# A change to a kernel

A Trainium2 kernel in raw Bass. Each change is traced through the code before it is run; then its result is given, and at the end why.

## The inputs

From the reference program:

~~~python
kernel_name = 'mk_flamingo_gated_d1_seqx_r8_214b67'
~~~

The reference program's inputs, by name, type and shape:

~~~text
x: float32 [32, 64, 256]
ctx_2048: float32 [32, 64, 256]
g_xattn: float32 [1]
g_ffn: float32 [1]
L0_xattn_Wq: float32 [512, 64]
L0_xattn_Wkv: float32 [1024, 64]
L0_xattn_Wout: float32 [64, 512]
L0_xattn_bout: float32 [64]
L0_ffn_gate_w: float32 [8, 256]
L0_ffn_w1: float32 [8, 128, 256]
L0_ffn_w2: float32 [8, 256, 128]
L0_ffn_w3: float32 [8, 128, 256]
L0_ffn_ws1: float32 [128, 256]
L0_ffn_ws2: float32 [256, 128]
L0_ffn_ws3: float32 [128, 256]
~~~

## The kernel

This version passes the check below. Parts that the changes do not touch are left out, as marked.

~~~python
from contextlib import ExitStack
import numpy as np
import concourse.bass as bass
from concourse import mybir
F32 = mybir.dt.float32
F32R = mybir.dt.float32r
ALU = mybir.AluOpType
ACT = mybir.ActivationFunctionType
AX = mybir.AxisListType
P = 128
B, C, N = 32, 64, 256
HEADS, DH = 8, 64
E_ROUTED, INTER = 8, 128
EXPERTS = E_ROUTED + 1
D = N
PAIRS = B // 2
JB = N // P
DB = D // P
# ... lines 19 to 23 left out
EARLY = PAIRS - 2
W_COLS = 2 * DB * INTER + D
RING = ["G0", "G1", "S0", "G2", "S1", "G3", "S2", "S3", "S4", "S5", "S6", "S7"]
BANKS = 3
RN = len(RING)
K_ID, K_HEAD, K_FOLD, K_DEN, K_RANK, K_LOW, K_PAIR = 0, 128, 136, 200, 328, 336, 337
K_KEPT = K_PAIR
K_COLS = K_PAIR + HEADS * P
def constants():
    k = np.zeros((P, K_COLS), np.float32)
    k[:, K_ID:K_ID + P] = np.eye(P)
# ... lines 35 to 41 left out
    for use in range(4):
        at = K_DEN + 32 * use
        k[:, at + use] = k[:, at + use + 4] = 1
        if use == 0:
# ... lines 46 to 48 left out
    k[:, K_RANK:K_RANK + E_ROUTED] = E_ROUTED - np.arange(E_ROUTED)
    return k
def need(eng, sem, value):
    if not isinstance(value, int) or value > 0:
        eng.wait_ge(sem, value)
def build(nc, x, ctx_in, g_xattn, g_ffn, wq, wk, wv, woT, bout, gateT, w_all, consts, out):
    with ExitStack() as stack:
# ... lines 56 to 59 left out
        def sem(name):
            return stack.enter_context(nc.semaphore(name))
        kst = sb("kst", [P, K_KEPT])
# ... lines 63 to 70 left out
        hgf = sb("hgf", [P, 1])
        minus_half = sb("minus_half", [P, 1])
        eps = sb("eps", [P, 1])
        gate_t = sb("gate_t", [P, DB, E_ROUTED])
# ... lines 75 to 77 left out
        x1 = sb("x1", [P, PAIRS, D])
# ... lines 79 to 82 left out
        xn2 = sb("xn2", [P, D])
        xt = sb("xt", [P, DB, P])
        xth = sb("xth", [P, DB, B * C], F32R)
        xtl = sb("xtl", [P, DB, B * C], F32R)
        logit = sb("logit", [P, PAIRS, E_ROUTED])
        top = sb("top", [P, PAIRS])
        score = sb("score", [P, PAIRS, E_ROUTED])
        left = sb("left", [P, PAIRS, E_ROUTED])
        hit = sb("hit", [P, PAIRS, E_ROUTED])
        pick = sb("pick", [P, PAIRS, E_ROUTED])
        comb = sb("comb", [P, PAIRS, EXPERTS])
# ... lines 94 to 119 left out
        ps = [bank(f"ps{t}") for t in range(BANKS)]
        pt = [bank("pt0"), bank("pt1")]
        po, pz, pm = bank("po"), bank("pz"), bank("pm")
        th, hs, g = ([ex[h].rearrange("p b i -> p (b i)") for h in hs_] for hs_ in ((0, 1), (2, 3), (4, 5, 6, 7)))
        gh, gl = ([t[:, JB * r:JB * r + 2, :].rearrange("p h j -> p (h j)") for r in range(4)] for t in (ghl[0], ghs[0]))
        y_banks = [(ps[2], po), (pz, pm)]
# ... lines 126 to 138 left out
        bn_done = sem("bn_done")
# ... lines 140 to 147 left out
        ring_filled = sem("ring_filled")
        u_filled = sem("u_filled")
        gh_done = sem("gh_done")
        gs_done = sem("gs_done")
        gl_done = sem("gl_done")
        u_done = sem("u_done")
        max_done = sem("max_done")
        mt_filled = sem("mt_filled")
        mt_done = sem("mt_done")
        st_done = sem("st_done")
        exp_done = sem("exp_done")
        av_done = sem("av_done")
        z_done = sem("z_done")
        os_done = sem("os_done")
        recip_done = sem("recip_done")
        rzh_done = sem("rzh_done")
        rzc_done = sem("rzc_done")
        ez_done = sem("ez_done")
        rb_done = sem("rb_done")
        mul_done = sem("mul_done")
        add_done = sem("add_done")
        sum_done = sem("sum_done")
        y_done = sem("y_done")
        xr_done = sem("xr_done")
        res_done = sem("res_done")
        bnt_done = sem("bnt_done")
        statt_done = sem("statt_done")
        vet_done = sem("vet_done")
        rstdt_done = sem("rstdt_done")
        xn2_done = sem("xn2_done")
        tr_done = sem("tr_done")
        xt_done = sem("xt_done")
        xth_done = sem("xth_done")
        xtl_done = sem("xtl_done")
        lg_filled = sem("lg_filled")
        lg_done = sem("lg_done")
        wh_done = sem("wh_done")
        wl_done = sem("wl_done")
        rt_done = sem("rt_done")
        left_done = sem("left_done")
        rexp_done = sem("rexp_done")
        shared_done = sem("shared_done")
        hu_filled = sem("hu_filled")
        th_done = sem("th_done")
        hs_done = sem("hs_done")
        g_done = sem("g_done")
        ghi_done = sem("ghi_done")
        glo_done = sem("glo_done")
        y2_filled = sem("y2_filled")
        y2_done = sem("y2_done")
        out_done = sem("out_done")
        def body_loop(eng, step, finish):
            step(0, 0)
            step(0, 1)
            with eng.Fori(1, PAIRS - 1) as it:
                step(it, 0)
                step(it, 1)
            step(PAIRS - 1, 0)
            step(PAIRS - 1, 1)
            finish()
        def known(v, limit):
            return not isinstance(v, int) or v < limit
        def w1_of(w, m, db):
            return w[:, (m * DB + db) * INTER:(m * DB + db + 1) * INTER]
        def w2_of(w):
            return w[:, 2 * DB * INTER:]
        def expert_loop(eng, unit):
            steps = (EXPERTS - 1) // 2
            with eng.Fori(0, steps - 1) as it:
                for j in range(2 * CHUNKS):
                    unit(CHUNKS + 2 * CHUNKS * it + j, j, it)
            for j in range(2 * CHUNKS):
                unit(CHUNKS + 2 * CHUNKS * (steps - 1) + j, j, steps - 1)
        block = stack.enter_context(nc.Block())
        @block.sync
        def _(sp):
            def load(b, q, b_after):
                need(sp, xn_done, b_after)
                for r in (0, C):
                    sp.dma_start(raw_x[q][r:r + C, :], x[bass.ds(b, 1), :, :].rearrange("o c n -> (o c) n")).then_inc(x_in[q], 16)
                need(sp, cl_done, b_after)
                for r in (0, C):
                    sp.dma_start(raw_c[q][r:r + C, :], ctx_in[bass.ds(b, 1), :, :].rearrange("o c n -> (o c) n")).then_inc(c_in[q], 16)
# ... lines 231 to 234 left out
            sp.dma_start(kst[:, :], consts[:, 0:K_KEPT]).then_inc(setup_in, 16)
# ... lines 236 to 239 left out
            for t, g in enumerate((g_xattn, g_ffn)):
                sp.dma_start(gates[:, t:t + 1], g.rearrange("(a o) -> a o", a=1).broadcast_to([P, 1])).then_inc(small_in, 16)
            for r in (0, C):
                sp.dma_start(bo[r:r + C, :], bout.rearrange("(c o) -> c o", o=1)).then_inc(small_in, 16)
            sp.dma_start(gate_t[:, :, :], gateT.rearrange("(k p) e -> p k e", p=P)).then_inc(small_in, 16)
            def weights(e, q):
                need(sp, wl_done, e - 1)
                sp.dma_start(w_raw[q][:, :], w_all[bass.ds(e, 1), :, :].rearrange("o p w -> (o p) w")).then_inc(w_in[q], 16)
            weights(0, 0)
            weights(1, 1)
            def step(it, p):
                s = 2 * it + p
                if known(s + 2, B):
                    load(s + 2, p, s + 1)
                if p == 1:
                    need(sp, res_done, it)
                    sp.dma_start(xr[:, :], x[bass.ds(2 * it, 2), :, :].rearrange("b c n -> (b c) n")).then_inc(xr_in, 16)
# ... lines 257 to 271 left out
        def _(pe):
            pe.wait_ge(setup_in, 16 * 10)
            for h in range(HEADS):
                r, k = DH * (h % 2), h // 2
                pe.matmul(ps[h % 2][:, P * k:P * k + P], wk2[r:r + DH, k, :, :].rearrange("d r c -> d (r c)"),
                          wq2[r:r + DH, k, :, :].rearrange("d r c -> d (r c)"), start=True, stop=True)
            for h in range(HEADS):
                r, k = DH * (h % 2), h // 2
                mm = pe.matmul(pt[h % 2][:, C * k:C * k + C], wv2[r:r + DH, k, :, :].rearrange("d r c -> d (r c)"),
                               wo[r:r + DH, k, :], start=True, stop=True)
            mm.then_inc(mprod_done, 1)
# ... lines 283 to 285 left out
            def ring(use, b, q):
                k = RING.index(use)
                bank_ = ps[k % BANKS]
                before, back = RING[(k - BANKS) % RN], b if k >= BANKS else b - 1
                i = int(before[1])
                if before[0] == "G":
# ... lines 292 to 295 left out
                i = int(use[1])
                if use[0] == "G":
                    need(pe, cl_done, b + 1)
                    for h in range(2):
                        pe.matmul(bank_[:, N * h:N * h + N], mhl[:, 2 * i + h, :], ch[q][:, :], start=True, stop=False)
                        mm = pe.matmul(bank_[:, N * h:N * h + N], mhl[:, 2 * i + h, :], cl[q][:, :], start=False, stop=True)
                else:
                    need(pe, gl_done, 4 * b + i // 2 + 1)
                    need(pe, xh_done, b + 1)
                    for ib in range(JB):
                        mm = pe.matmul(bank_[:, N * ib:N * ib + N], xh[q][:, P * ib:P * ib + P], ghl[q][:, i, :], start=True, stop=True)
                mm.then_inc(ring_filled, 1)
            def values(b, q, i, free_sem, free_at):
# ... lines 309 to 311 left out
                pe.matmul(po[:, :], ch[q][:, js], nhl[:, :, :].rearrange("p h c -> p (h c)"), start=True, stop=False)
                pe.matmul(po[:, :], cl[q][:, js], nhl[:, :, :].rearrange("p h c -> p (h c)"), start=False, stop=True).then_inc(u_filled, 1)
            def max_rows(b, free_sem, free_at):
                need(pe, max_done, 8 * b + 8)
                need(pe, free_sem, free_at)
                for ib in range(JB):
                    mm = pe.matmul(pm[:, P * ib:P * ib + P], nmax[:, ib, :], ident_r[:, :], start=True, stop=True)
                mm.then_inc(mt_filled, 1)
            def scores(s, p, h):
                if h == 0:
                    need(pe, xl_done, s + 1)
                    need(pe, mt_done, s + 1)
                    need(pe, gs_done, 4 * s + 4)
                need(pe, exp_done, 8 * s + h - 1)
                for jb in range(JB):
                    js = slice(P * jb, P * jb + P)
                    pe.matmul(pt[h % 2][:, N * jb:N * jb + N], ghl[p][:, h, js], xh[p][:, :], start=True, stop=False)
                    mm = pe.matmul(pt[h % 2][:, N * jb:N * jb + N], ghs[p][:, h, js], xlm[p][:, :], start=False, stop=True)
                mm.then_inc(st_done, 1)
            def weighted(s, p, k, free_sem, free_at):
                need(pe, exp_done, 8 * s + 2 * k + 2)
                need(pe, u_done, 2 * s + 2)
                need(pe, free_sem, free_at)
                for jb in range(JB):
                    for r in range(2):
                        h = 2 * k + r
                        mm = pe.matmul(po[C * r:C * r + C, 0:N], u[p][:, jb, h, :], ex[h][:, jb, :],
                                       start=(jb == 0), stop=(jb == JB - 1))
                mm.then_inc(av_done, 1)
            def denominators(s, k):
                need(pe, ez_done, 8 * s + 4 * k + 4)
                if k == 0:
                    need(pe, recip_done, 2 * s)
                for ib in range(JB):
                    for t in range(4):
                        at = K_DEN + 32 * (2 * k + ib)
                        mm = pe.matmul(pz[32 * t:32 * t + 32, 0:P], kst[:, at:at + 32], ez[t][:, P * ib:P * ib + P],
                                       start=(k == 0 and ib == 0), stop=(k == 1 and ib == JB - 1))
                mm.then_inc(z_done, 1)
            def spread(f, k, free_sem, free_at):
                need(pe, rzc_done, f + 1)
                need(pe, free_sem, free_at)
                for r in range(2 * JB):
                    mm = pe.matmul(pm[:, P * r:P * r + P], pair_r[:, 2 * JB * k + r, :], rzc[:, :], start=True, stop=True)
                mm.then_inc(rb_done, 1)
            def fold(pair, free_sem, free_at):
                need(pe, sum_done, 2 * pair + 2)
                need(pe, free_sem, free_at)
                for r in range(2):
                    mm = pe.matmul(pm[C * r:C * r + C, 0:N], kst[:, K_FOLD:K_FOLD + C], acc[r][:, :], start=True, stop=True)
                mm.then_inc(y_done, 1)
            def turn(pair, free_sem, free_at):
# ... lines 364 to 375 stand in the diff
            values(0, 0, 0, mhl_done, 0)
            values(0, 0, 1, u_done, 1)
            ring("G0", 1, 1)
            ring("G1", 1, 1)
            max_rows(0, mhl_done, 0)
            def step(it, p):
                s, q = 2 * it + p, 1 - p
                n, f = s + 1, s - 1
                nxt = known(n, B)
                fin = not isinstance(s, int) or s > 0
                tok = p == 1 and (not isinstance(it, int) or it > 0)
                def r(*uses):
                    if nxt:
# ... lines 389 to 405 stand in the diff
                r("S2")
                scores(s, p, 3)
# ... lines 408 to 429 stand in the diff
                if tok:
                    route(it - 1)
# ... lines 432 to 441 stand in the diff
                    pe.wait_ge(xtl_done, TILES * (c + 1))
                if c == 0:
                    pe.wait_ge(wl_done, e + 1)
                need(pe, g_done, k - 1)
                cols = slice(CHUNK * c, CHUNK * (c + 1))
                for m, bank_ in enumerate((ps[j % 2], pt[j % 2])):
                    for db in range(DB):
                        pe.matmul(bank_[:, :], w1_of(w_hi[q], m, db), xth[:, db, cols], start=(db == 0), stop=False)
                        pe.matmul(bank_[:, :], w1_of(w_hi[q], m, db), xtl[:, db, cols], start=False, stop=False)
                        mm = pe.matmul(bank_[:, :], w1_of(w_lo[q], m, db), xth[:, db, cols], start=False, stop=(db == DB - 1))
                mm.then_inc(hu_filled, 1)
            def second(k, j, q):
                r = j % 4
                pe.wait_ge(glo_done, k + 1)
                for half in range(2):
                    bank_ = y_banks[j % 2][half]
                    need(pe, y2_done, 2 * (k - LAG) + half + 1)
                    for t in range(2):
                        o = bank_[:, D * t:D * t + D]
                        rows = slice(P * (2 * half + t), P * (2 * half + t) + P)
                        pe.matmul(o, gh[r][:, rows], w2_of(w_hi[q]), start=True, stop=False)
                        pe.matmul(o, gh[r][:, rows], w2_of(w_lo[q]), start=False, stop=False)
# ... lines 464 to 483 stand in the diff
                    first(k, j, 1 + 2 * step + j // CHUNKS, (1 + j // CHUNKS) % 2)
                    second(k - LAG, j + LAG, (j + LAG) // CHUNKS % 2)
                expert_loop(pe, unit)
                for k in range(CHUNKS * EXPERTS - LAG, CHUNKS * EXPERTS):
                    second(k, k, 0)
            body_loop(pe, step, finish)
        @block.scalar
        def _(act):
            def g_high(b, q, i):
# ... lines 493 to 498 stand in the diff
                act.activation(u[q][:, i, :, :].rearrange("p h c -> p (h c)"), po[:, :], ACT.Copy).then_inc(u_done, 1)
            def max_in(b, q):
                need(act, mt_filled, b + 1)
                act.activation(xlm[q][C:C + HEADS, :], pm[C:C + HEADS, 0:N], ACT.Copy).then_inc(mt_done, 1)
            def context_high(b, q, i):
                need(act, c_in[q], 32 * i)
                need(act, u_filled, 2 * (b - 1))
                act.activation(ch[q][:, :], raw_c[q][:, :], ACT.Copy).then_inc(ch_done, 1)
            def weights_high(e, q, i):
                need(act, w_in[q], 16 * i)
                need(act, y2_filled, 2 * CHUNKS * (e - 1))
                act.activation(w_hi[q][:, :], w_raw[q][:, :], ACT.Copy).then_inc(wh_done, 1)
            def expo(s, h):
                need(act, st_done, 8 * s + h + 1)
                need(act, av_done, 4 * (s - 1) + h // 2 + 1)
                need(act, ez_done, 8 * (s - 1) + h + 1)
                act.activation(ex[h][:, :, :].rearrange("p b i -> p (b i)"), pt[h % 2][:, :], ACT.Exp).then_inc(exp_done, 1)
            def sums_out(s, p, k):
                need(act, av_done, 4 * s + k + 1)
                if k == 0:
                    need(act, sum_done, s - 1)
                act.activation(os_[p][:, k, :], po[:, 0:N], ACT.Copy).then_inc(os_done, 1)
            def rz_high(f):
                need(act, recip_done, 2 * f + 2)
                need(act, rzc_done, f)
                act.activation(rzh[:, :], rz[:, :], ACT.Copy).then_inc(rzh_done, 1)
            def turned(pair):
# ... lines 526 to 532 stand in the diff
            act.wait_ge(mprod_done, 1)
            for r in range(2):
                act.activation(mhl[:, r:HEADS:2, :], ps[r][:, :].rearrange("p (k c) -> p k c", c=P), ACT.Copy).then_inc(mhi_done, 1)
            for r in range(2):
                act.activation(nhl[:, r:HEADS:2, :], pt[r][:, 0:4 * C].rearrange("p (k c) -> p k c", c=C), ACT.Copy).then_inc(mhi_done, 1)
            act.wait_ge(small_in, 16 * 5)
            act.activation(tg[:, :], gates[:, :], ACT.Tanh).then_inc(tanh_done, 1)
# ... lines 540 to 549 stand in the diff
                s, q = 2 * it + p, 1 - p
                n, f = s + 1, s - 1
                nxt = known(n, B)
                fin = not isinstance(s, int) or s > 0
                tok = p == 1 and (not isinstance(it, int) or it > 0)
# ... lines 555 to 570 stand in the diff
                    rz_high(f)
                sums_out(s, p, 0)
                if known(s + 2, B):
                    context_high(s + 2, p, it + 2)
                expo(s, 4)
                if nxt:
                    u_out(n, q, 1)
                else:
                    router_exp(0, slice(0, EARLY))
                expo(s, 5)
                sums_out(s, p, 1)
# ... lines 582 to 592 stand in the diff
            def router_exp(part, pairs):
                act.wait_ge(left_done, part + 1)
                act.activation(score[:, pairs, :], left[:, pairs, :], ACT.Exp).then_inc(rexp_done, 1)
            def tanh_half(k, j):
                act.wait_ge(hu_filled, k + 1)
                need(act, hs_done, k - 1)
                act.activation(th[j % 2], ps[j % 2][:, :], ACT.Tanh, scale=0.5).then_inc(th_done, 1)
            def hidden_high(k, j):
                act.wait_ge(g_done, k + 1)
                need(act, y2_filled, 2 * (k - 3))
                act.activation(gh[j % 4], g[j % 4], ACT.Copy).then_inc(ghi_done, 1)
            def finish():
                sums_out(B - 1, 1, 2)
                sums_out(B - 1, 1, 3)
                rz_high(B - 1)
                tanh_half(0, 0)
                hidden_high(0, 0)
                tanh_half(1, 1)
# ... lines 611 to 616 stand in the diff
                hidden_high(3, 3)
                def unit(k, j, step):
                    e = 1 + 2 * step + j // CHUNKS
                    if j % CHUNKS == 2 and known(e + 1, EXPERTS):
                        weights_high(e + 1, j // CHUNKS, 2 + step)
                    tanh_half(k, j)
                    hidden_high(k, j)
                expert_loop(act, unit)
            body_loop(act, step, finish)
        @block.vector
        def _(dve):
            dve.memset(nmax[:, :, :].bitcast(F32), 0.0).then_inc(zero_done, 1)
            for q in range(2):
                dve.memset(xlm[q][C:P, :].bitcast(F32), 0.0).then_inc(zero_done, 1)
            dve.wait_ge(setup_in, 16 * 10)
            dve.tensor_scalar(ident_r[:, :], kst[:, K_ID:K_ID + P], 1.0, None, ALU.mult).then_inc(consts_done, 1)
            for t in range(2):
                dve.tensor_scalar(pair_r[:, 4 * t:4 * t + 4, :].rearrange("p k m -> p (k m)"), k_pair[t], 1.0, None, ALU.mult).then_inc(consts_done, 1)
            def stats(b, q, i):
                need(dve, x_in[q], 32 * i)
# ... lines 637 to 646 stand in the diff
                stats(q, q, 1)
                dve.wait_ge(bn_done, q + 1)
                aggregate(q, q)
            for q in range(2):
                sel = dve.tensor_copy(ghs[q][C:P, :, :], kst[C:P, K_HEAD:K_HEAD + HEADS].unsqueeze(2).broadcast_to([C, HEADS, N]))
            sel.then_inc(consts_done, 1)
            for t, (dst, src, w) in enumerate(((mhl, ps, P), (mhl, ps, P), (nhl, pt, C), (nhl, pt, C))):
                r = t % 2
# ... lines 655 to 661 stand in the diff
            dve.wait_ge(tg_done, 2)
            dve.tensor_copy(comb[:, :, E_ROUTED], hgf[:, :].broadcast_to([P, PAIRS])).then_inc(shared_done, 1)
            def g_low(b, q, i):
                need(dve, gh_done, 4 * b + i + 1)
                lo = ghl[q][C:P, 2 * i:2 * i + 2, :].rearrange("p h j -> p (h j)")
                dve.tensor_tensor(lo, ps[RING.index(f"G{i}") % BANKS][C:P, :], lo.bitcast(F32), ALU.subtract).then_inc(gl_done, 1)
            def maxima(b, h):
                k = RING.index(f"S{h}")
                need(dve, ring_filled, RN * b + k + 1)
                dve.tensor_reduce(nmax[:, :, C + h], ps[k % BANKS][:, :].rearrange("p (b j) -> p b j", j=N), AX.X, ALU.max, negate=True).then_inc(max_done, 1)
            def recip(f, half):
                cols = slice(64 * half, 64 * half + 64)
                need(dve, z_done, 2 * f + 2)
                need(dve, rzc_done, f)
                dve.reciprocal(rz[:, cols], pz[:, cols]).then_inc(recip_done, 1)
            def rz_split(f):
                need(dve, rzh_done, f + 1)
                need(dve, rb_done, 2 * f)
                dve.scalar_tensor_tensor(out=rzc[:, :], in0=rzh[:, :].bitcast(F32), scalar=kst[:, K_LOW:K_LOW + 1], in1=rz[:, :],
                                         op0=ALU.mult, op1=ALU.add).then_inc(rzc_done, 1)
            def divide(f, fp, k):
                need(dve, rb_done, 2 * f + k + 1)
                need(dve, os_done, 4 * f + 2 * k + 2)
                o = os_[fp][:, 2 * k:2 * k + 2, :].rearrange("p k i -> p (k i)")
                dve.tensor_tensor(o, o, pm[:, :], ALU.mult).then_inc(mul_done, 1)
            def residual(pair):
                need(dve, y_done, pair + 1)
                need(dve, xr_done, pair + 1)
                dve.scalar_tensor_tensor(out=x1_of(pair), in0=pm[:, 0:N], scalar=tg[:, 0:1], in1=xr[:, :],
                                         op0=ALU.mult, op1=ALU.add).then_inc(res_done, 1)
            def x1_of(pair):
                return x1[:, bass.ds(pair, 1), :].rearrange("p o d -> p (o d)")
            def token_stats(pair):
                dve.bn_stats(bn6t[:, :], x1_of(pair)).then_inc(bnt_done, 1)
            def token_aggregate():
                dve.bn_aggr(mvt[:, :], bn6t[:, :]).then_inc(statt_done, 1)
            def token_norm(pair):
                need(dve, rstdt_done, pair + 1)
                need(dve, tr_done, pair)
# ... lines 701 to 714 stand in the diff
                nxt = known(n, B)
                fin = not isinstance(s, int) or s > 0
                late = not isinstance(it, int) or it > 0
                tok = p == 1 and late
                def m(*hs):
# ... lines 720 to 732 stand in the diff
                if nxt:
# ... lines 734 to 743 stand in the diff
                    token_stats(it - 1)
                    need(dve, bnt_done, it)
                m(3)
                if tok:
                    token_aggregate()
# ... lines 749 to 775 stand in the diff
                router_steps[0] += 1
                dve.wait_ge(rt_done, router_steps[0])
            def wide(pairs):
                return top[:, pairs].unsqueeze(2).broadcast_to([P, pairs.stop - pairs.start, E_ROUTED])
            def router_start(pairs):
                dve.wait_ge(lg_done, pairs.stop)
                small(dve.tensor_reduce(top[:, pairs], logit[:, pairs, :], AX.X, ALU.max))
                dve.tensor_tensor(left[:, pairs, :], logit[:, pairs, :], wide(pairs), ALU.subtract).then_inc(left_done, 1)
            def router_pick(part, pairs):
                scores_, left_, hit_ = score[:, pairs, :], left[:, pairs, :], hit[:, pairs, :]
                pick_ = pick[:, pairs, :]
                rank = kst[:, K_RANK:K_RANK + E_ROUTED].unsqueeze(1).broadcast_to([P, pairs.stop - pairs.start, E_ROUTED])
                dve.wait_ge(rexp_done, part + 1)
                small(dve.tensor_reduce(top[:, pairs], scores_, AX.X, ALU.add))
                small(dve.reciprocal(top[:, pairs], top[:, pairs]))
                small(dve.tensor_tensor(scores_, scores_, wide(pairs), ALU.mult))
                src = scores_
                for t in range(2):
                    small(dve.tensor_reduce(top[:, pairs], src, AX.X, ALU.max))
                    small(dve.tensor_tensor(hit_, src, wide(pairs), ALU.is_equal))
                    small(dve.tensor_tensor(hit_, hit_, rank, ALU.mult))
                    small(dve.tensor_reduce(top[:, pairs], hit_, AX.X, ALU.max))
                    small(dve.tensor_tensor(pick_ if t == 0 else hit_, hit_, wide(pairs), ALU.is_equal))
                    if t == 0:
                        small(dve.scalar_tensor_tensor(out=left_, in0=pick_, scalar=-2.0, in1=scores_, op0=ALU.mult, op1=ALU.add))
                        src = left_
                small(dve.tensor_tensor(hit_, pick_, hit_, ALU.add))
                small(dve.scalar_tensor_tensor(out=comb[:, pairs, 0:E_ROUTED], in0=hit_, scalar=hgf[:, 0:1], in1=scores_, op0=ALU.mult, op1=ALU.mult))
            def hidden(k, j):
                q, r = j % 2, j % 4
                dve.wait_ge(th_done, k + 1)
                dve.scalar_tensor_tensor(out=hs[q], in0=th[q], scalar=1.0, in1=ps[q][:, :], op0=ALU.add, op1=ALU.mult).then_inc(hs_done, 1)
                dve.wait_ge(hs_done, k + 1)
                need(dve, glo_done, k - 3)
                dve.tensor_tensor(g[r], hs[q], pt[q][:, :], ALU.mult).then_inc(g_done, 1)
            def add_expert(k, j, e):
                for half in range(2):
                    dve.wait_ge(y2_filled, 2 * k + half + 1)
                    need(dve, y2_done, 2 * k + half - 1)
                    for t in range(2):
                        tile = TILES * (j % CHUNKS) + 2 * half + t
                        mm = dve.scalar_tensor_tensor(out=x1[:, tile, :], in0=y_banks[j % 2][half][:, D * t:D * t + D],
                                                      scalar=comb[:, tile, bass.ds(e, 1)], in1=x1[:, tile, :], op0=ALU.mult, op1=ALU.add)
                    mm.then_inc(y2_done, 1)
            def finish():
# ... lines 821 to 827 left out
                residual(PAIRS - 1)
                need(dve, res_done, PAIRS)
                token_stats(PAIRS - 1)
                need(dve, bnt_done, PAIRS)
                token_aggregate()
                token_norm(PAIRS - 1)
                hidden(2, 2)
                logits_out(PAIRS - 1)
                router_start(slice(EARLY, PAIRS))
                add_expert(0, 0, 0)
                hidden(3, 3)
                router_pick(1, slice(EARLY, PAIRS))
# ... lines 840 to 847 left out
        def _(pool):
            pool.memset(minus_half[:, :], -0.5).then_inc(zero_done, 1)
            pool.memset(eps[:, :], EPS).then_inc(zero_done, 1)
            def rstd_of(b, q):
                need(pool, stats_done, b + 1)
                need(pool, xn_done, b - 1)
                pool.tensor_tensor(ve[q][:, :], mv[q][:, 1:2], eps[:, :], ALU.add).then_inc(ve_done, 1)
                need(pool, ve_done, b + 1)
                pool.tensor_tensor(rstd[q][:, :], ve[q][:, :], minus_half[:, :], ALU.pow).then_inc(rstd_done, 1)
# ... lines 857 to 865 left out
            rstd_of(0, 0)
            rstd_of(1, 1)
# ... lines 868 to 870 left out
            def add_keys(s, h):
                need(pool, exp_done, 8 * s + h + 1)
                if h % 4 == 0:
                    need(pool, z_done, 2 * s + h // 4)
                pool.tensor_tensor(ez[h % 4][:, :], ex[h][:, 0, :], ex[h][:, 1, :], ALU.add).then_inc(ez_done, 1)
            def add_heads(f, fp, folded):
                need(pool, mul_done, 2 * f + 2)
# ... lines 878 to 882 left out
                pool.tensor_tensor(acc[fp][:, :], o[:, 0, :], o[:, 1, :], ALU.add).then_inc(sum_done, 1)
            def weights_low(e, q):
                need(pool, wh_done, e + 1)
                pool.tensor_tensor(w_lo[q][:, :], w_raw[q][:, :], w_hi[q][:, :].bitcast(F32), ALU.subtract).then_inc(wl_done, 1)
            def residual_x(it):
                need(pool, xr_in, 16 * (it + 1))
                pool.tensor_tensor(xr[:, :], xr[:, :], tgb[:, :].broadcast_to([P, N]), ALU.add).then_inc(xr_done, 1)
            def token_rstd(pair):
                need(pool, statt_done, pair + 1)
                pool.tensor_tensor(vet[:, :], mvt[:, 1:2], eps[:, :], ALU.add).then_inc(vet_done, 1)
                need(pool, vet_done, pair + 1)
                need(pool, xn2_done, pair)
                pool.tensor_tensor(rstdt[:, :], vet[:, :], minus_half[:, :], ALU.pow).then_inc(rstdt_done, 1)
            def token_low(pair):
                cols = bass.ds(P * pair, P)
                need(pool, xth_done, pair + 1)
                pool.tensor_tensor(xtl[:, :, cols], xt[:, :, :], xth[:, :, cols].bitcast(F32), ALU.subtract).then_inc(xtl_done, 1)
            def step(it, p):
                s, q = 2 * it + p, 1 - p
                n, f = s + 1, s - 1
                fin = not isinstance(s, int) or s > 0
                late = not isinstance(it, int) or it > 0
                tok = p == 1 and late
                if fin:
                    for h in range(6, 8):
                        add_keys(f, h)
                if known(n, B):
                    x_low(n, q)
                add_keys(s, 0)
# ... lines 912 to 927 stand in the diff
                    token_low(it - 1)
                if not known(s + 2, B):
                    weights_low(p, p)
            def hidden_low(k, j):
                pool.wait_ge(ghi_done, k + 1)
                need(pool, y2_filled, 2 * (k - 3))
                pool.tensor_tensor(gl[j % 4], g[j % 4], gh[j % 4].bitcast(F32), ALU.subtract).then_inc(glo_done, 1)
            def finish():
                for h in range(6, 8):
                    add_keys(B - 1, h)
                residual_x(PAIRS - 1)
                hidden_low(0, 0)
                add_heads(B - 1, 1, PAIRS - 1)
                token_rstd(PAIRS - 1)
                hidden_low(1, 1)
                token_low(PAIRS - 1)
                hidden_low(2, 2)
                hidden_low(3, 3)
                def unit(k, j, step):
                    e = 1 + 2 * step + j // CHUNKS
                    if j % CHUNKS == 2 and known(e + 1, EXPERTS):
                        weights_low(e + 1, j // CHUNKS)
                    hidden_low(k, j)
                expert_loop(pool, unit)
            body_loop(pool, step, finish)
def kernel(**inputs):
    from concourse import bacc
    from concourse.bass_utils import run_bass_kernel_spmd
    def get(name):
# ... lines 957 to 960 left out
    w13T = np.stack([w1, w3], axis=1).reshape(EXPERTS, 2, INTER, DB, P).transpose(0, 4, 1, 3, 2).reshape(EXPERTS, P, -1)
# ... lines 962 to 975 left out
~~~

## The check

Each version is built for the chip and then run in the instruction-level simulator with its race detector on. The run must end, and the outputs must be finite and agree with the reference within bounds. A version can fail by a data race, a semaphore race, a deadlock, NaN or inf, wrong values, a read of memory that it has not written, or a refusal by the build. The simulator fills memory that was never written with NaN and refuses most reads of bytes that still belong to an earlier tile.

## Change 1, to the kernel above

~~~diff
--- before.py
+++ after.py
@@ -364,12 +364,12 @@
                 need(pe, xn2_done, pair + 1)
                 need(pe, free_sem, free_at)
                 for db in range(DB):
-                    mm = pe.transpose(pm[:, P * db:P * db + P], xn2[:, P * db:P * db + P], kst[:, K_ID:K_ID + P])
+                    mm = pe.transpose(po[:, P * db:P * db + P], xn2[:, P * db:P * db + P], kst[:, K_ID:K_ID + P])
                 mm.then_inc(tr_done, 1)
             def route(pair):
                 need(pe, xt_done, pair + 1)
                 for db in range(DB):
-                    mm = pe.matmul(pm[:, 0:E_ROUTED], xt[:, db, :], gate_t[:, db, :], start=(db == 0), stop=(db == DB - 1))
+                    mm = pe.matmul(po[:, 0:E_ROUTED], xt[:, db, :], gate_t[:, db, :], start=(db == 0), stop=(db == DB - 1))
                 mm.then_inc(lg_filled, 1)
             for use in RING:
                 ring(use, 0, 0)
@@ -389,17 +389,22 @@
                         for use in uses:
                             ring(use, n, q)
                 if fin:
-                    weighted(f, q, 2, os_done, 4 * f + 2)
+                    if p == 0 and (not isinstance(it, int) or it > 1):
+                        weighted(f, q, 2, lg_done, it - 1)
+                    else:
+                        weighted(f, q, 2, os_done, 4 * f + 2)
+                r("S0")
                 scores(s, p, 0)
-                r("S0", "G2")
+                r("G2")
                 if fin:
                     weighted(f, q, 3, os_done, 4 * f + 3)
                 scores(s, p, 1)
                 if fin:
                     denominators(f, 1)
-                r("S1", "G3")
+                r("S1")
                 if nxt:
                     values(n, q, 0, *((os_done, 4 * s) if fin else (u_done, 2)))
+                r("G3")
                 scores(s, p, 2)
                 if tok:
                     fold(it - 1, mt_done, s + 1)
@@ -408,22 +413,22 @@
                 r("S3")
                 weighted(s, p, 0, *((u_done, 2 * n + 1) if nxt else (os_done, 4 * s)))
                 scores(s, p, 4)
-                r("S4")
-                if fin:
-                    spread(f, 0, *((res_done, it) if tok else (mt_done, s + 1)))
                 if nxt:
                     values(n, q, 1, os_done, 4 * s + 1)
+                r("S4")
+                if fin:
+                    spread(f, 0, *((res_done, it) if tok else (mt_done, s + 1)))
                 scores(s, p, 5)
                 r("S5")
                 weighted(s, p, 1, *((u_done, 2 * n + 2) if nxt else (os_done, 4 * s + 1)))
+                r("S6")
                 if fin:
                     spread(f, 1, mul_done, 2 * f + 1)
                 denominators(s, 0)
+                r("S7")
                 scores(s, p, 6)
-                r("S6")
-                if tok:
-                    turn(it - 1, mul_done, 2 * f + 2)
-                r("S7")
+                if tok:
+                    turn(it - 1, os_done, 4 * s + 2)
                 scores(s, p, 7)
                 if known(s + 2, B):
                     ring("G0", s + 2, p)
@@ -432,10 +437,7 @@
                 if known(s + 2, B):
                     ring("G1", s + 2, p)
                 if nxt:
-                    if tok:
-                        max_rows(n, lg_done, it)
-                    else:
-                        max_rows(n, mul_done, 2 * f + 2)
+                    max_rows(n, mul_done, 2 * f + 2)
             def first(k, j, e, q):
                 c = j % CHUNKS
                 if isinstance(e, int) and e == 0:
@@ -464,20 +466,20 @@
                         mm = pe.matmul(o, gl[r][:, rows], w2_of(w_hi[q]), start=False, stop=True)
                     mm.then_inc(y2_filled, 1)
             def finish():
-                weighted(B - 1, 1, 2, os_done, 4 * B - 2)
+                weighted(B - 1, 1, 2, lg_done, PAIRS - 1)
                 weighted(B - 1, 1, 3, os_done, 4 * B - 1)
                 denominators(B - 1, 1)
                 first(0, 0, 0, 0)
-                spread(B - 1, 0, lg_done, PAIRS - 1)
+                spread(B - 1, 0, mul_done, 2 * B - 2)
                 spread(B - 1, 1, mul_done, 2 * B - 1)
                 first(1, 1, 0, 0)
                 fold(PAIRS - 1, mul_done, 2 * B)
                 first(2, 2, 0, 0)
-                pe.wait_ge(os_done, 4 * B)
-                second(0, 0, 0)
-                turn(PAIRS - 1, res_done, PAIRS)
+                turn(PAIRS - 1, os_done, 4 * B)
                 route(PAIRS - 1)
                 pe.wait_ge(lg_done, PAIRS)
+                second(0, 0, 0)
+                pe.wait_ge(res_done, PAIRS)
                 second(1, 1, 0)
                 first(3, 3, 0, 0)
                 def unit(k, j, step):
@@ -493,6 +495,9 @@
                 need(act, ring_filled, RN * b + RING.index(f"G{i}") + 1)
                 src = ps[RING.index(f"G{i}") % BANKS]
                 act.activation(ghl[q][:, 2 * i:2 * i + 2, :].rearrange("p h j -> p (h j)"), src[:, :], ACT.Copy).then_inc(gh_done, 1)
+            def g_again(b, q, i):
+                need(act, ring_filled, RN * b + RING.index(f"G{i}") + 1)
+                src = ps[RING.index(f"G{i}") % BANKS]
                 act.activation(ghs[q][0:C, 2 * i:2 * i + 2, :].rearrange("p h j -> p (h j)"), src[0:C, :], ACT.Copy).then_inc(gs_done, 1)
             def u_out(b, q, i):
                 need(act, u_filled, 2 * b + i + 1)
@@ -526,7 +531,8 @@
                 need(act, tr_done, pair + 1)
                 need(act, lg_filled, pair)
                 need(act, xtl_done, pair)
-                act.activation(xt[:, :, :].rearrange("p b t -> p (b t)"), pm[:, 0:D], ACT.Copy).then_inc(xt_done, 1)
+                act.activation(xt[:, :, :].rearrange("p b t -> p (b t)"), po[:, 0:D], ACT.Copy).then_inc(xt_done, 1)
+            def turned_high(pair):
                 need(act, xt_done, pair + 1)
                 act.activation(xth[:, :, bass.ds(P * pair, P)], xt[:, :, :], ACT.Copy).then_inc(xth_done, 1)
             context_high(0, 0, 1)
@@ -540,10 +546,12 @@
             for use in RING:
                 if use[0] == "G":
                     g_high(0, 0, int(use[1]))
+                    g_again(0, 0, int(use[1]))
             u_out(0, 0, 0)
             u_out(0, 0, 1)
             context_high(1, 1, 1)
             g_high(1, 1, 0)
+            g_again(1, 1, 0)
             g_high(1, 1, 1)
             max_in(0, 0)
             def step(it, p):
@@ -555,16 +563,19 @@
                 def g_(i):
                     if nxt:
                         g_high(n, q, i)
+                        g_again(n, q, i)
                 if fin:
                     sums_out(f, q, 2)
                 expo(s, 0)
+                if nxt:
+                    g_again(n, q, 1)
                 g_(2)
                 expo(s, 1)
                 if fin:
                     sums_out(f, q, 3)
-                g_(3)
                 if nxt:
                     u_out(n, q, 0)
+                g_(3)
                 expo(s, 2)
                 expo(s, 3)
                 if fin:
@@ -582,11 +593,14 @@
                 if not known(s + 2, B):
                     weights_high(p, p, 1)
                 expo(s, 6)
+                if tok:
+                    turned(it - 1)
                 expo(s, 7)
                 if tok:
-                    turned(it - 1)
+                    turned_high(it - 1)
                 if known(s + 2, B):
                     g_high(s + 2, p, 0)
+                    g_again(s + 2, p, 0)
                     g_high(s + 2, p, 1)
                 if nxt:
                     max_in(n, q)
@@ -611,6 +625,7 @@
                 hidden_high(1, 1)
                 tanh_half(2, 2)
                 turned(PAIRS - 1)
+                turned_high(PAIRS - 1)
                 hidden_high(2, 2)
                 router_exp(1, slice(EARLY, PAIRS))
                 tanh_half(3, 3)
@@ -637,10 +652,11 @@
                 dve.bn_stats(bn6[q][:, :], raw_x[q][:, :]).then_inc(bn_done, 1)
             def aggregate(b, q):
                 dve.bn_aggr(mv[q][:, :], bn6[q][:, :]).then_inc(stats_done, 1)
-            def norm(b, q):
+            def norm_high(b, q):
                 need(dve, rstd_done, b + 1)
                 need(dve, st_done, 8 * (b - 1))
                 dve.tensor_scalar(xh[q][:, :], raw_x[q][:, :], mv[q][:, 0:1], rstd[q][:, 0:1], ALU.subtract, ALU.mult).then_inc(xh_done, 1)
+            def norm_full(b, q):
                 need(dve, xl_done, b)
                 dve.tensor_scalar(xn[:, :], raw_x[q][0:C, :], mv[q][0:C, 0:1], rstd[q][0:C, 0:1], ALU.subtract, ALU.mult).then_inc(xn_done, 1)
             for q in range(2):
@@ -655,7 +671,8 @@
                 dve.wait_ge(mhi_done, t + 1)
                 lo = dst[C:P, r:HEADS:2, :]
                 dve.tensor_tensor(lo, src[r][C:P, 0:4 * w].rearrange("p (k c) -> p k c", c=w), lo.bitcast(F32), ALU.subtract).then_inc(mhl_done, 1)
-            norm(0, 0)
+            norm_high(0, 0)
+            norm_full(0, 0)
             dve.wait_ge(tanh_done, 1)
             dve.tensor_tensor(tgb[:, :], tg[:, 0:1], bo[:, :], ALU.mult).then_inc(tg_done, 1)
             dve.tensor_scalar(hgf[:, :], tg[:, 1:2], 0.5, None, ALU.mult).then_inc(tg_done, 1)
@@ -701,14 +718,16 @@
                 dve.tensor_scalar(xn2[:, :], x1_of(pair), mvt[:, 0:1], rstdt[:, 0:1], ALU.subtract, ALU.mult).then_inc(xn2_done, 1)
             def logits_out(pair):
                 need(dve, lg_filled, pair + 1)
-                dve.tensor_copy(logit[:, bass.ds(pair, 1), :].rearrange("p o e -> p (o e)"), pm[:, 0:E_ROUTED]).then_inc(lg_done, 1)
+                dve.tensor_copy(logit[:, bass.ds(pair, 1), :].rearrange("p o e -> p (o e)"), po[:, 0:E_ROUTED]).then_inc(lg_done, 1)
             for use in RING:
                 if use[0] == "G":
                     g_low(0, 0, int(use[1]))
                 if use[0] == "S":
                     maxima(0, int(use[1]))
+            norm_high(1, 1)
             g_low(1, 1, 0)
             g_low(1, 1, 1)
+            norm_full(1, 1)
             def step(it, p):
                 s, q = 2 * it + p, 1 - p
                 n, f = s + 1, s - 1
@@ -720,13 +739,13 @@
                     if nxt:
                         for h in hs:
                             maxima(n, h)
-                if nxt:
-                    norm(n, q)
-                else:
+                if not nxt:
                     router_start(slice(0, EARLY))
                 m(0)
                 if nxt:
                     g_low(n, q, 2)
+                if known(s + 2, B):
+                    stats(s + 2, p, it + 2)
                 m(1)
                 if fin:
                     recip(f, 0)
@@ -734,10 +753,15 @@
                     g_low(n, q, 3)
                 if fin:
                     recip(f, 1)
+                if known(s + 2, B):
+                    need(dve, bn_done, s + 3)
                 if tok:
                     residual(it - 1)
+                m(2)
+                if known(s + 2, B):
+                    aggregate(s + 2, p)
+                if tok:
                     need(dve, res_done, it)
-                m(2)
                 if fin:
                     rz_split(f)
                 if tok:
@@ -749,27 +773,23 @@
                 m(4)
                 if fin:
                     divide(f, q, 0)
-                if known(s + 2, B):
-                    stats(s + 2, p, it + 2)
                 m(5)
                 if tok:
                     token_norm(it - 1)
+                m(6)
                 if fin:
                     divide(f, q, 1)
-                if known(s + 2, B):
-                    need(dve, bn_done, s + 3)
-                m(6)
-                if known(s + 2, B):
-                    aggregate(s + 2, p)
                 m(7)
-                if known(s + 2, B):
-                    g_low(s + 2, p, 0)
                 if not nxt:
                     router_pick(0, slice(0, EARLY))
+                if known(s + 2, B):
+                    norm_high(s + 2, p)
+                    g_low(s + 2, p, 0)
                 if tok:
                     logits_out(it - 1)
                 if known(s + 2, B):
                     g_low(s + 2, p, 1)
+                    norm_full(s + 2, p)
             router_steps = [0]
             def small(ins):
                 ins.then_inc(rt_done, 1)
@@ -912,16 +932,16 @@
                 if p == 0 and late:
                     residual_x(it - 1)
                 add_keys(s, 1)
+                add_keys(s, 2)
+                if known(s + 2, B):
+                    rstd_of(s + 2, p)
                 if tok:
                     token_rstd(it - 1)
-                add_keys(s, 2)
                 add_keys(s, 3)
                 if known(s + 2, B):
                     context_low(s + 2, p)
                 if fin:
                     add_heads(f, q, it if p == 1 else it - 1)
-                if known(s + 2, B):
-                    rstd_of(s + 2, p)
                 for h in range(4, 6):
                     add_keys(s, h)
                 if tok:
~~~

### Trace

1. Hunks, in the diff's order.
- `turn` and `route` write `po` instead of `pm`.
- PE step: `weighted(f, q, 2, ...)` takes `lg_done, it - 1` on some even steps; S0, `values`, S4, S6, S7 and `turn` move, and `turn` waits on `os_done, 4 * s + 2`.
- `max_rows` always waits on `mul_done, 2 * f + 2`.
- PE finish: new waits for `weighted`, `spread`, `turn`, `second`.
- ACT: `g_high` is split into `g_high` and `g_again` (`gh_done`, `gs_done`); `turned` is split and reads `po`; `u_out` moves ahead of G3.
- DVE: `norm` is split and moved to the end of the step before; `stats`, `aggregate`, `divide` move; `logits_out` reads `po`.
- Pool: `rstd_of` comes earlier and `token_rstd` later.

2. `turn` into `po`: is the bank free? Its previous writer is `weighted(s, p, 1, ...)`, and `sums_out(s, p, 1)` reads it, giving `os_done` 4s+2. For s=3 that is 14, and `turn` waits for 14. ACT runs that `sums_out` before `expo(s, 6)`, which needs only `scores(s, p, 6)`, issued before `turn`, so there is no cycle. `turned` reads `po`; `route` waits on `xt_done, pair + 1` before overwriting it. `logits_out` reads it and increments `lg_done`. These three are ordered.

3. Who protects `po` after `route`? The next PE write there is `weighted(f, q, 2, lg_done, it - 1)` on the following even step. The step for (it=1, p=1) routes pair 0, so `lg_done` is 1; at it=2 the wait is for 1. For it=2..15 this covers `logits_out`, and through `turn` it also covers `os_done` 4f+2. The finish waits for 15, matching pair 14. These trips close.

4. The first trip of the loop is different. `body_loop` runs `step(0, 0)`, `step(0, 1)` and then `eng.Fori(1, PAIRS - 1)`, so it=1 is a loop value and not an int. The test `p == 0 and (not isinstance(it, int) or it > 1)` is therefore true when the loop is traced, for it=1 also. There s=2, f=1, and the wait is `lg_done >= 0`, which any state meets. The branch holding `os_done, 4 * f + 2` (6) is not emitted. Step (0,1) had tok false, so no `turn` took that wait either.

Which accesses meet? `weighted(1, 1, 1, ...)` writes `po`, and `sums_out(1, 1, 1)` on ACT reads `po[:, 0:N]`. `weighted(1, 1, 2, ...)` on PE overwrites `po[..., 0:N]`.

5. Is that pair ordered by another wait? PE work after `weighted(1, 1, 1)` in step s=1:
- S6 and S7 of n=2 wait on `max_done` and `gl_done` counts from earlier work.
- `spread(0, 1, mul_done, 1)` follows `divide(0, 1, 0)`, which needs `os_done` 2.
- `denominators(1, 0)` needs `ez_done` 12.
- `scores(1, 1, 6)` and `scores(1, 1, 7)` need `exp_done` 13 and 14.
- G0 and G1 of batch 3 need `cl_done` 4, from `context_low(3, 1)`, which Pool issues before `add_keys(1, 4)`. Their banks last held S5 and S6. The release lines 292-295 are left out, but the readers of those banks are `maxima` of batch 2 on DVE.
- `max_rows(2, mul_done, 2)` needs `max_done` 24. On DVE `maxima(2, 7)` follows `divide(0, 1, 1)`, which waits on `os_done` 4.
- `weighted(1, 1, 2)` itself needs `exp_done` 14 and `u_done` 4.

ACT's order is `expo(s, 4)`, `u_out(n, q, 1)`, `expo(s, 5)`, `sums_out(s, p, 1)`, then `expo(s, 6)`. `exp_done` 14 is the increment of `expo(1, 5)`, just ahead of the `sums_out`. Only 15, `gh_done` of batch 3, `mt_done` 3 or `os_done` 6 would show ACT past the read, and none is waited on before this write. `scores(2, 0, 0)`, which takes `mt_done`, comes after it. DVE's `g_low(3, 1, 0)`, which follows a later ACT instruction, stands after `maxima(2, 7)`.

So the ACT read and the PE write of one bank have no order. The Trainium skill's PSUM page says that a TensorE write and a ScalarE read of the same bank × quadrant at once is a `PSUM_COLLISION`, and that such accesses need a semaphore guard by bank.

6. `pm`: at s=0, `max_rows(1, mul_done, 0)` has no wait, but `scores(0, 0, 0)` took `mt_done` 1 first. For later s, `mul_done` 2f+2 covers both `divide` reads. In the finish, `spread(31, 0, mul_done, 62)` follows the second divide of f=30. `second(1, 1, 0)` uses `pm` after `res_done` 16. `second(0, 0, 0)` uses `po` after `lg_done` 16.

7. `g_again`: the prologue does (1,0), step s does 1, 2, 3 of n and then 0 of s+2, so `gs_done` stays in index order and reaches 4s+4 for `scores`. The bank release of G uses stands in the left-out lines, so its `gs_done` part cannot be read.

8. `norm_high(s + 2, p)` overwrites `xh[p]` after `st_done` 8(s+1), which is `scores(s, p, 7)`, its last reader. It needs `rstd_done` s+3: Pool runs `rstd_of` after `add_keys(s, 2)`, DVE's `aggregate` after `m(2)`, and nothing in that chain waits on a later item. `stats(s + 2, p, it + 2)` awaits `x_in`; that load waits on `xn_done` s+1, given two steps earlier. `norm_full(s + 2, p)` waits on `xl_done` s+2, from `x_low(s + 1)` at the start of the same Pool step.

9. PE `values(n, q, 0)` now precedes G3, and ACT `u_out(n, q, 0)` precedes `g_(3)`: the orders match. `os_done` 4s is `sums_out(f, q, 3)`, issued after `expo(s, 1)`, whose scores are issued earlier. No deadlock appears.

10. Weighing: the one fault is at loop trip it=1, p=0, where the wait for `os_done` 6 became a wait for `lg_done` 0. It lies on every run, since the missing order does not depend on data, though in time the read probably finishes long before the write. A detector that judges by semaphore order should report ACT's read of `po` against PE's write. Values would likely be right, so a pass remains possible only if the detector looks at actual overlap. The forecast is a data race on `po`.

Verdict before the run: it fails with a data race (chance of passing: 11 in 100).

### Result

The version failed with a data race.

~~~text
PsumBankConflict: PSUM bank conflict (core 0): PE WRITE(po) and the earlier Activation READ(po) both use PSUM bank 5, partitions 0-31, and nothing orders them: the earlier instruction is Activation instruction #62 and engine PE is only synchronized with Activation instructions through #61.
Prior Instruction I-2244 : ACT Activation wait:S[av_done]>=6 out=[dt.float32@os1_set+256:[[1024, 128], [1, 256]]] in=[dt.float32@po_set:[[512, 128], [1, 256]], 0, 1, 0] func=ActivationFunctionType.Copy  update:S[os_done]++1
Current Instruction I-633 :  PE Matmult wait:S[lg_done]>=R[PE_tmp_630] out=[dt.float32@po_set:[[512, 64], [1, 256]]] in=[dt.float32@ex4_set:[[512, 128], [1, 256]], dt.float32@u1_set+256:[[1024, 128], [1, 64]]] start_tensor_calc=True stop_tensor_calc=False tile_size=(128, 64) tile_position=(0, 0) 
~~~

## Trying a fix

Steps 4 and 5 found this fault. The message's `av_done` >= 6 reader is `sums_out(1, 1, 1)`, giving `os_done` 6. PE's `weighted(1, 1, 2)` waits on `lg_done` 0 at it=1; ACT #62 is that reader, and PE has synchronized only through #61. The repair restores the `os_done` wait there.

~~~diff
--- before.py
+++ after.py
@@ -391,4 +391,5 @@
                 if fin:
                     if p == 0 and (not isinstance(it, int) or it > 1):
+                        need(pe, os_done, 4 * f + 2)
                         weighted(f, q, 2, lg_done, it - 1)
                     else:
~~~

At it=1, p=0 the added wait asks for `os_done` 6, which the conflicting read itself supplies. From it=2 on, `turn` has already taken that same count, so the wait adds no new order and no cycle. The `lg_done` wait still guards `logits_out`. In `finish`, `turn` of pair 14 covers the matching count. The remaining risk is a second fault, most likely around the moved ring uses, whose release lines are left out. Chance of passing: 84 in 100.

The patched version passed the check.

The run confirms that restoring `os_done` at it=1 orders the read before PE's write; the patched version was not run on a chip. The patch cures the fault. From it=2 on the added wait repeats a count that `turn` has already taken, so there it adds no order. The lost overlap is the unsafe one at it=1, and no part of the change is given up. The forecast's second fault did not appear; its placing near the left-out release lines was a guess.

## Why change 1 failed

Before the change, every call of `weighted(f, q, 2, ...)` waited on `os_done, 4 * f + 2`, which protected ACT's read of `po` at the loop's first trip too.

The deciding rule is on the Trainium skill's PSUM page: a TensorE write and a ScalarE read of one bank × quadrant at once raise `PSUM_COLLISION`, hardware does not arbitrate, and colliding reads mostly return wrong data. A chip is exposed whenever they overlap (not run).

The trace in hindsight. Steps 4 and 5 decided it, and both hold on the deciding point.

One list is incomplete. Step 5 says "Only 15, `gh_done` of batch 3, `mt_done` 3 or `os_done` 6 would show ACT past the read". `g_again(3, 1, 0)` also follows the read, so `gs_done` 13 would show it too; PE takes no such wait in the printed lines before the write, so the finding stands. Step 5 also names the calls `divide(0, 1, 0)` and `divide(0, 1, 1)`; at s=1 the code's `q` is 0, so they are `divide(0, 0, 0)` and `divide(0, 0, 1)`, with the same `os_done` counts 2 and 4. Step 2's "needs only `scores(s, p, 6)`" is too narrow: `expo(s, 6)` also waits on `av_done` 4s and `ez_done` 8s - 1, both from the batch before, so its conclusion stands. Step 6 says that `max_rows(1, mul_done, 0)` "has no wait"; only its `mul_done` wait is empty, and the call still waits on `max_done` 16. Its argument from `mt_done` 1 stands.

Step 7 leaves the G bank release open because those lines are left out. The patched version differs from the failing one by a single wait, so its pass shows, for the checker, that the release, the moved norms and the other reuse of `po` hold together with that wait. No run tested any of these hunks alone.

To carry over. When a wait that frees a bank or buffer is replaced by a wait on another counter inside a loop traced with a symbolic index, compute the new wait's value at the loop's first trip and check that it, or another wait, still covers the previous accesses that it protected.
